# A change to a kernel

A Trainium2 kernel in raw Bass. Each change is traced through the code before it is run; then its result is given, and at the end why.

## The inputs

From the reference program:

~~~python
kernel_name = 'mk_flamingo_gated_d4_seqx_r8_b9ae39'
~~~

The reference program's inputs, by name, type and shape:

~~~text
x: float32 [8, 56, 128]
ctx_1024: float32 [8, 1500, 128]
mask_BxS2_ff1: float32 [8, 1500]
mask_BxS2_bk0: bool [8, 1500]
g_xattn: float32 [4]
g_ffn: float32 [4]
L0_xattn_wq: float32 [128, 128]
L0_xattn_wk: float32 [128, 128]
L0_xattn_wv: float32 [128, 128]
L0_xattn_ln_gamma: float32 [128]
L0_xattn_ln_beta: float32 [128]
L0_xattn_dense_w: float32 [128, 128]
L0_xattn_dense_b: float32 [128]
L0_ffn_w_gate: float32 [512, 128]
L0_ffn_w_up: float32 [512, 128]
L0_ffn_w_down: float32 [128, 512]
L1_xattn_q_w: float32 [128, 128]
L1_xattn_q_b: float32 [128]
L1_xattn_k_w: float32 [128, 128]
L1_xattn_k_b: float32 [128]
L1_xattn_v_w: float32 [128, 128]
L1_xattn_v_b: float32 [128]
L1_xattn_o_w: float32 [128, 128]
L1_xattn_o_b: float32 [128]
L1_ffn_router_w: float32 [16, 128]
L1_ffn_gate_up_w: float32 [16, 128, 256]
L1_ffn_down_w: float32 [16, 128, 128]
L1_ffn_shared_gate_w: float32 [256, 128]
L1_ffn_shared_up_w: float32 [256, 128]
L1_ffn_shared_down_w: float32 [128, 256]
L2_xattn_ln_x_w: float32 [128]
L2_xattn_ln_x_b: float32 [128]
L2_xattn_ln_l_w: float32 [128]
L2_xattn_ln_l_b: float32 [128]
L2_xattn_Wq: float32 [128, 512]
L2_xattn_Wkv: float32 [128, 1024]
L2_xattn_q_scale: float32 [64]
L2_xattn_k_scale: float32 [64]
L2_xattn_Wo: float32 [512, 128]
L2_xattn_ln_o_w: float32 [128]
L2_xattn_ln_o_b: float32 [128]
L2_ffn_w1: float32 [512, 128]
L2_ffn_b1: float32 [512]
L2_ffn_w2: float32 [128, 512]
L2_ffn_b2: float32 [128]
L2_ffn_gamma: float32 [128]
L2_ffn_beta: float32 [128]
L3_xattn_Wv: float32 [128, 128]
L3_xattn_Wk: float32 [128, 128]
L3_xattn_Wq: float32 [128, 128]
L3_xattn_Wo: float32 [128, 128]
L3_xattn_bo: float32 [128]
L3_ffn_gate_w: float32 [8, 128]
L3_ffn_gate_up_w: float32 [8, 1024, 128]
L3_ffn_down_w: float32 [8, 128, 512]
~~~

## The kernel

This version passes the check below. Parts that the changes do not touch are left out, as marked.

~~~python
from contextlib import ExitStack, contextmanager
import numpy as np
import concourse.bass as bass
from concourse import mybir
F32 = mybir.dt.float32
F16 = mybir.dt.float16
BF16 = mybir.dt.bfloat16
U8 = mybir.dt.uint8
ALU = mybir.AluOpType
ACT = mybir.ActivationFunctionType
AX = mybir.AxisListType
D = 128
B = 8
S = 56
N = B * S
NT = 4
# ... lines 17 to 21 left out
H16, HD16 = 16, 8
# ... lines 23 to 28 left out
NEG = -1e30
CST = {}
_at = 0
for _name, _n in (("ident", D), ("blk", D), ("causal", S), ("cosq", N), ("sinq", N), ("cosk", N), ("sink", N),
                  ("rot", D), ("mean", D), ("hmask", 16), ("numA", 3 * D), ("denA", 3 * D),
# ... lines 34 to 37 left out
def constants():
# ... lines 39 to 43 left out
    put("ident", np.eye(D))
    put("blk", f[:, None] // HD16 == f[None, :] // HD16)
    causal = np.where(np.arange(S)[None, :] > np.arange(64)[:, None], NEG, 0.0)
    put("causal", np.concatenate([causal, causal]))
    half = HD16 // 2
    freqs = np.float32(1.0) / np.float32(10000.0) ** (np.arange(half, dtype=np.float32) / np.float32(half))
    ang = np.tile(np.arange(S, dtype=np.float32), B)[None, :] * freqs[f % half][:, None]
    cos, sin = np.cos(ang), np.sin(ang)
    put("cosk", cos)
    put("sink", sin)
    put("cosq", cos * np.float32(HD16 ** -0.5))
    put("sinq", sin * np.float32(HD16 ** -0.5))
    rot = np.zeros((D, D))
    for i in f:
        if i % HD16 < half:
            rot[i + half, i] = -1.0
        else:
            rot[i - half, i] = 1.0
    put("rot", rot)
    put("mean", np.ones((D, D)))
    put("hmask", f[:, None] // HD16 == np.arange(16)[None, :])
    num_a, den_a = np.zeros((D, 3, D)), np.zeros((D, 3, D))
    num_b, den_b = np.zeros((D, 2, D)), np.zeros((D, 2, D))
    for g in range(4):
        for h in range(3):
            for d in range(HD16):
                num_a[32 * g + 8 * h + d, h, (3 * g + h) * 8 + d] = 1.0
                den_a[32 * g + 24, h, (3 * g + h) * 8 + d] = 1.0
    for g in range(2):
        for h in range(2):
            for d in range(HD16):
# ... lines 75 to 83 left out
    for g in range(4):
        for hh in range(4):
            for d in range(HD16):
# ... lines 87 to 90 left out
    pad = np.zeros((2, 8, C), np.float16)
    pad[0, 0] = 1.0
    return c, sel, pad
A_LOADS = 8
N_LOADS = 14
# ... lines 96 to 105 stand in the diff
class Chain:
    def __init__(self, eng, sem):
        self.eng, self.sem, self.n, self.turns = eng, sem, 0, None
    def step(self, ins):
        ins.then_inc(self.sem, 1)
        self.n += 1
    def sync(self):
        self.eng.wait_ge(self.sem, self.n if self.turns is None else self.turns + self.n)
    def link(self, ins):
        self.step(ins)
        self.sync()
    @contextmanager
    def loop(self, i, per_turn, turns):
        before = self.n
        self.turns = i * per_turn
        yield
        assert self.n - before == per_turn, self.n - before
        self.turns = None
        self.n = before + per_turn * turns
class Count:
    def __init__(self, eng, sem):
        self.eng, self.sem, self.n = eng, sem, 0
    def next(self, k=1):
        self.n += k
        self.eng.wait_ge(self.sem, self.n)
def a_uses(b):
    return 0 if isinstance(b, int) and b == 0 else 21 * b - 12
def build(nc, io, out):
    ctx = ExitStack()
    with ctx:
        def sb(name, shape, dt=F32):
            return ctx.enter_context(nc.sbuf_tensor(name, shape, dt))[tuple(slice(0, n) for n in shape)]
        def sem(name):
            return ctx.enter_context(nc.semaphore(name))
# ... lines 140 to 143 left out
        d_att = nc.dram_tensor("d_att", (B, H16, S, HD16), F32).ap()
# ... lines 145 to 147 left out
        ps = ctx.enter_context(nc.psum_tensor("ps", [128, 8, 512], F32))
        cst = sb("cst", [D, CST_N])
        sel = sb("sel", [D, 2, 4, D], F16)
        vec = sb("vec", [D, len(V128), D])
# ... lines 152 to 180 left out
        def cs(name, rows=D):
            a, b = CST[name]
            return cst[0:rows, a:b]
        ident = cs("ident")
        def spread(name, rows=TT, n=NT):
            return vec[0:rows, V128.index(name), :].unsqueeze(1).broadcast_to([rows, n, D])
        ARENA = 35100
        arena = sb("arena", [D, ARENA])
        at = [0]
        def carve(shape, dt=F32):
            n = int(np.prod(shape[1:]))
            words = n if dt == F32 else (n + 1) // 2
            a = arena[0:shape[0], at[0]:at[0] + words]
            at[0] += words
            assert at[0] <= ARENA, at[0]
            if dt != F32:
                a = a.bitcast(dt)
            if len(shape) == 2:
                return a
            names = "abcd"[:len(shape) - 1]
            return a.rearrange("p (" + " ".join(names) + ") -> p " + " ".join(names),
                               **dict(zip(names[1:], shape[2:])))
        c_in = [carve([KP, KT, D]) for _ in range(2)]
        cln = [carve([KP, KT, D]) for _ in range(2)]
        cT = [carve([D, KT, KP]) for _ in range(2)]
        clnT = [carve([D, 2, C], F16) for _ in range(2)]
# ... lines 207 to 211 left out
        k_hi = [carve([D, C], F16) for _ in range(2)]
        k_lo = [carve([D, C], F16) for _ in range(2)]
        v3 = [carve([KP, KT, 192]) for _ in range(2)]
# ... lines 215 to 218 left out
        at[0] = 0
# ... lines 220 to 223 left out
        xT2 = carve([D, N])
        xT3 = carve([D, N])
# ... lines 226 to 239 left out
        exs = [carve([D, N]) for _ in range(2)]
        core_end = at[0]
        kvm = carve([D, B, D])
        kvt = carve([D, B, D])
        ksm = carve([D, B, 16])
        at0 = carve([S, B, D])
        rd0 = carve([S, B, 16])
# ... lines 247 to 263 stand in the diff
        wts = carve([TT, NT, E1])
        l1_end = at[0]
        at[0] = core_end
        clnT_s = [carve([D, 2, CL], F16) for _ in range(2)]
        cln_s = [carve([KP, KT + 1, D + 1]) for _ in range(2)]
# ... lines 269 to 272 left out
        sscl = [carve([KP, N]) for _ in range(2)]
        pexp = [carve([KP, N]) for _ in range(2)]
# ... lines 275 to 277 left out
        at[0] = max(at[0], l1_end)
# ... lines 279 to 284 left out
        at[0] = core_end
        kst = [carve([D, 4, C], F16) for _ in range(2)]
        v3s = [carve([KP, KT, 192]) for _ in range(2)]
# ... lines 288 to 292 left out
        p3 = [carve([KP, 16, S]) for _ in range(2)]
# ... lines 294 to 300 left out
        at[0] = core_end
        h3 = [carve([D, 4, N]) for _ in range(2)]
# ... lines 303 to 322 left out
        rn_sq, rn_sd = sem("l2_key_squares"), sem("l2_key_norms")
        dve_s, pool_s, act_s = sem("dve_steps"), sem("pool_steps"), sem("act_steps")
        pe_passed = sem("tensor_waits_passed")
        operand, product = sem("operand_ready"), sem("product_ready")
        to_act, from_act = sem("act_input_ready"), sem("act_output_ready")
        ln_var, ln_rstd = sem("variance_ready"), sem("rstd_ready")
        ctx_done = sem("context_pass_done")
# ... lines 330 to 336 stand in the diff
        ex_ld = [sem(f"expert_loaded{i}") for i in range(2)]
        ex_gu, ex_act, ex_h = sem("expert_gate_up"), sem("expert_activated"), sem("expert_hidden")
        ex_dn, ex_w, ex_acc = sem("expert_down"), sem("expert_weighted"), sem("expert_added")
        ld_m = sem("layer_weights_loaded")
        st_m = sem("latents_stored")
# ... lines 342 to 346 left out
        l3_ld = [[sem(f"l3_keys_loaded{i}_{u}") for u in range(3)] for i in range(2)]
# ... lines 348 to 355 left out
        def batch(t, b):
            names = "abcd"[:len(t.shape) - 2]
            return t[bass.ds(b, 1)].rearrange("o p " + " ".join(names) + " -> (o p) " + " ".join(names))
        k3_in = d_k3.rearrange("n g e (s d) c -> n s (g e) d c", s=3)
        @block.sync
        def _(sp):
            def load_context(b, p):
                src = io["ctx"][bass.ds(b, 1)].rearrange("o (p j) d -> (o p) j d", j=KT)
# ... lines 364 to 367 left out
            first = [(ident, io["cst"][:, 0:D]), (w_l0[:, 0, :], io["L0_wk"]), (w_l0[:, 1, :], io["L0_wv"]),
                     (w_k3, io["L3_wkT"]), (w_v3, io["L3_wvT"]),
                     (em, io["mask"].rearrange("b (p j) -> p b j", j=KT)), (w_k2, io["L2_wk"]),
                     (vec[:, 0:n_first, :], io["vec"][0:n_first].unsqueeze(0).broadcast_to([D, n_first, D]))]
# ... lines 372 to 374 left out
            rest = [(wraw, io["wquant"]), (cst[:, D:CST_N], io["cst"][:, D:CST_N]),
                    (vec[:, n_first:, :], io["vec"][n_first:].unsqueeze(0)
                     .broadcast_to([D, len(V128) - n_first, D])),
                    (sel, io["sel"]), (kmask, io["kmask"].rearrange("b (p j) -> p b j", j=KT)),
                    (w_q0, io["L0_wq"]), (w_d0, io["L0_wd"]), (w_r3, io["L3_router"]), (w_q3, io["L3_wqT"]),
                    (w_o3, io["L3_woT"]), (qks, io["qks"].unsqueeze(0).broadcast_to([D, 2, HD8])),
                    (b1v, io["b1"].unsqueeze(0).broadcast_to([D, FF])),
                    (gates, io["gates"].unsqueeze(0).broadcast_to([D, 8])),
# ... lines 383 to 385 left out
            def store_results(b, p):
# ... lines 387 to 389 left out
                for s, part in enumerate((k_hi[p], k_lo[p], k_hi[p])):
                    sp.dma_start(k3_in[bass.ds(b, 1), s].rearrange("o h d c -> (o h) d c"), part).then_inc(st[p], 16)
# ... lines 392 to 395 left out
            with sp.Fori(0, B // 2 - 1) as i:
# ... lines 397 to 406 left out
            for e in range(2):
                sp.dma_start(c56[S * e:S * e + S], io["ctx"].rearrange("(t e) s d -> e s t d", e=2)[e, 0:S])\
                    .then_inc(l1_ld, 16)
            sp.dma_start(w_l1, io["L1_w"]).then_inc(l1_ld, 16)
            sp.dma_start(w_col1, io["L1_cols"]).then_inc(l1_ld, 16)
            sp.dma_start(w_r1, io["L1_router"]).then_inc(l1_ld, 16)
# ... lines 413 to 419 left out
            sp.wait_ge(l0_att, 1)
# ... lines 421 to 435 left out
            def load_keys2(b, p):
                sp.dma_start(clnT_s[p][:, :, 0:C], batch(d_clnT, b)).then_inc(l2_ld[p], 16)
                sp.dma_start(clnT_s[p][:, :, C:CL], d_latT[:, :, bass.ds(b * S, S)]).then_inc(l2_ld[p], 16)
# ... lines 439 to 441 left out
                sp.dma_start(cln_s[p][0:S, KT, 0:D], d_lat[bass.ds(b * S, S), :]).then_inc(l2_ld[p], 16)
            for b in range(2):
                load_keys2(b, b)
            sp.wait_ge(ln_rstd, RSTD["latent_k"])
# ... lines 446 to 454 left out
            def load_keys3(b, p, u):
                src = d_k3[bass.ds(b, 1)].rearrange("o g e r c -> (o e) r g c")
                at = 500 * u
# ... lines 458 to 465 left out
            for p in range(2):
                for hh in range(4):
                    sp.dma_start(kst[p][32 * hh:32 * hh + 8],
                                 io["pad"][min(hh, 1)].unsqueeze(1).broadcast_to([8, 4, C])).then_inc(l3_pad, 16)
# ... lines 470 to 494 left out
        def _(pe):
            op = Count(pe, operand)
            def transposes(src, k):
                for t in range(NT):
                    last = pe.transpose(ps[0:D, k, TT * t:TT * t + TT], src[:, t, :], ident[0:TT, 0:TT])
                last.then_inc(product, 1)
            def by_tokens(srcT, w, k, cols=D):
# ... lines 502 to 504 left out
                mm.then_inc(product, 1)
# ... lines 506 to 525 left out
            def context(b, p, loads, first=False):
# ... lines 527 to 535 left out
                for u in range(3):
                    k = bank_a(b, u)
                    for j in range(4):
                        mm = pe.transpose(ps[0:D, k, KP * j:KP * j + KP], c_in[p][:, 4 * u + j, :],
                                          ident[0:KP, 0:KP])
# ... lines 541 to 563 left out
                if first:
                    pe.wait_ge(wsum_in, 1)
                    pe.matmul(ps[0:D, 7, 0:5], cs("mean"), mw, start=True, stop=True).then_inc(wsum, 1)
# ... lines 567 to 569 left out
                for u in range(3):
                    k = bank_d(6 + u)
                    for j in range(4):
                        mm = pe.transpose(ps[0:D, k, KP * j:KP * j + KP], cln[p][:, 4 * u + j, :],
                                          ident[0:KP, 0:KP])
                    mm.then_inc(d_full, 1)
            context(0, 0, 1, first=True)
            with pe.Fori(0, B // 2 - 1) as i:
# ... lines 578 to 583 left out
            for b in range(B):
                mm = pe.transpose(ps[0:D, b // 4, D * (b % 4):D * (b % 4) + D], kv_all[:, b, 0:D], ident)
            mm.then_inc(product, 1)
            op.next()
            for b in range(B):
                mm = pe.matmul(ps[0:D, 2 + b // 4, D * (b % 4):D * (b % 4) + D], kvt[:, b, :], w_l0[:, 1, :],
                               start=True, stop=True)
            mm.then_inc(product, 1)
# ... lines 592 to 596 left out
            transposes(y2, 4)
            op.next()
            for b in range(B):
                pe.matmul(ps[0:S, 6 + b // 4, D * (b % 4):D * (b % 4) + D], xT[:, S * b:S * b + S], kvm[:, b, :],
                          start=True, stop=True)
# ... lines 602 to 607 stand in the diff
            by_tokens(xT2, w_d0[:, :], 0)
            def quantised_ffn(first, n_first, second):
                op.next()
                zps = ps[0:D, 0, 0:256].bitcast(BF16)
                for t in range(NT):
                    mm = pe.transpose(zps[:, TT * t:TT * t + TT], zq[:, t, :], ident_h[0:TT, 0:TT])
                mm.then_inc(product, 1)
# ... lines 615 to 619 left out
                mm.then_inc(product, 1)
# ... lines 621 to 626 left out
                mm.then_inc(product, 1)
                op.next()
                for t in range(NT):
                    for c in range(4):
                        mm = pe.matmul(ps[0:TT, 2, D * t:D * t + D], hqT[:, c, TT * t:TT * t + TT],
                                       wquant[:, second, D * c:D * c + D], start=(c == 0), stop=(c == 3))
# ... lines 633 to 677 stand in the diff
                r, c = 64 * (h % 2), h // 2
                pe.matmul(ps[0:D, 6 + h % 2, D * c:D * c + D], w_vT2[r:r + 64, c, :], w_o2[r:r + 64, c, :],
                          start=True, stop=True)
            op.next()
            transposes(z, 0)
# ... lines 683 to 693 left out
            def expert1(turn, s, more=True):
# ... lines 695 to 700 left out
                for t in range(NT):
                    mm = pe.matmul(ps[0:TT, 6 + s % 2, D * t:D * t + D],
                                   (xT2, xT3)[s % 2][:, TT * t:TT * t + TT], w1(s % G1, s // G1 % 2, 2),
# ... lines 704 to 706 left out
            with pe.Fori(0, E1 // (2 * G1) - 1) as i:
# ... lines 708 to 714 left out
            for w in (w_q2, w_k2):
# ... lines 716 to 718 left out
                mm.then_inc(product, 1)
            op.next()
            for c in range(4):
                for t in range(NT):
                    mm = pe.transpose(ps[0:D, c, TT * t:TT * t + TT], big[:, t, D * c:D * c + D],
                                      ident[0:TT, 0:TT])
            mm.then_inc(product, 1)
            op.next()
            for h in range(H8):
                mm = pe.matmul(ps[0:D, (4 + h) % 8, 0:N], w_kT2[:, h // 2, :], qT2[:, h, :], start=True, stop=True)
                if h % 4 == 3:
                    mm.then_inc(product, 1)
            op.next()
            def sim2(b, p, t):
                rows, cols = (KP, KP * t) if t < KT else (S, C)
                pe.wait_ge(l2_sc, (KT + 1) * b + t + 1)
                if t == KT:
                    pe.nop().then_inc(pe_passed, 1)
                for n, (a, q) in enumerate(((0, 0), (0, 1), (1, 0))):
                    mm = pe.matmul(ps[0:rows, (t + p) % 2, 0:N].rearrange("p (h q) -> p h q", h=H8),
                                   clnT_s[p][:, a, cols:cols + rows], qtT[:, q, :, bass.ds(b * S, S)],
# ... lines 740 to 776 left out
            mm.then_inc(product, 1)
# ... lines 778 to 781 left out
            pe.matmul(ps[0:D, 1, 0:N], w_q3[:, :], xT, start=True, stop=True).then_inc(product, 1)
# ... lines 783 to 786 left out
            mm.then_inc(product, 1)
# ... lines 788 to 858 left out
            mm.then_inc(product, 1)
# ... lines 860 to 892 left out
        def _(act):
            act.nop().then_inc(a_free, 3)
            act.nop().then_inc(l2_p, 2)
            act.nop().then_inc(l3_p, 2)
# ... lines 897 to 909 left out
            def context(b, p, loads, first=False, more=True):
                for u in range(3):
                    k = bank_a(b, u)
                    act.copy(cT[p][:, 4 * u:4 * u + 4, :].rearrange("p j n -> p (j n)"), ps[0:D, k, 0:4 * KP])\
# ... lines 914 to 917 left out
                for u in range(3):
                    act.wait_ge(d_full, 9 * b + u + 1)
                    act.copy(k_hi[p][:, 500 * u:500 * u + 500], ps[0:D, 3 + u, 0:500]).then_inc(k_hi_ready, 1)
                act.wait_ge(l0_kn, b + 1)
                for u in range(6):
# ... lines 923 to 926 left out
                    act.copy(kraw[:, 2 * u:2 * u + 2, :], src[:, :, 0, :]).then_inc(a_free, 1)
# ... lines 928 to 931 left out
                for u in range(3):
# ... lines 933 to 935 left out
                    act.copy(dst[:, :, 0:128].rearrange("p j (g c) -> p j g c", c=32)[:, :, :, 0:24],
                             src[:, :, 0:96].rearrange("p j (g c) -> p j g c", c=24))
                    act.copy(dst[:, :, 128:192].rearrange("p j (g c) -> p j g c", c=32)[:, :, :, 0:16],
# ... lines 939 to 944 left out
                for u in range(3):
                    act.wait_ge(d_full, 9 * b + 6 + u + 1)
                    act.copy(clnT[p][:, 0, 500 * u:500 * u + 500], ps[0:D, 3 + u, 0:500]).then_inc(cln_hi, 1)
            context(0, 0, 1, first=True)
            with act.Fori(0, B // 2 - 1) as i:
# ... lines 950 to 953 left out
            act.wait_ge(rn_sq, 1)
            rn_flat = rn[:, :, :, :].rearrange("p b t h -> p (b t h)")
            act.activation(rn_flat, rn_flat, ACT.Sqrt).then_inc(rn_sd, 1)
            act.wait_ge(ld_w, N_LOADS * 16)
            act.activation(tg[:, :], gates[:, :], ACT.Tanh).then_inc(from_act, 1)
# ... lines 959 to 969 stand in the diff
                for p in range(2):
                    act.wait_ge(ex_gu, 2 * i + p + 1)
                    act.activation(exs[p], ps[0:D, 2 + 2 * p, 0:N], ACT.Silu).then_inc(ex_act, 1)
            act.wait_ge(product, PRODUCT["latent_q"])
            for t in range(NT):
# ... lines 975 to 977 left out
            act.wait_ge(product, PRODUCT["latent_k"])
            for t in range(NT):
                act.activation(big3[:, t, :], ps[0:TT, 4 + t, :], ACT.Square).then_inc(from_act, 1)
            act.wait_ge(product, PRODUCT["latent_qT"])
            act.wait_ge(l2_zero, 1)
            act.copy(qT2[64:D, 1::2, :], ps[64:D, 0:4, 0:N]).then_inc(from_act, 1)
            for half in range(2):
                act.wait_ge(product, PRODUCT["queries2"] + half)
                for h in range(4 * half, 4 * half + 4):
                    act.copy(qtT[:, 0, h, :], ps[0:D, (4 + h) % 8, 0:N]).then_inc(qt_hi, 1)
            with act.Fori(0, B // 2) as i:
                for p in range(2):
                    b = 2 * i + p
                    for t in range(KT + 1):
# ... lines 992 to 995 left out
                        bias = kbias[:, bass.ds(b, 1), t] if t < KT else lbias[0:S, :]
                        act.activation(pexp[(t + p) % 2][0:rows], sscl[(t + p) % 2][0:rows], ACT.Exp, bias=bias)\
# ... lines 998 to 1001 left out
            with act.Fori(0, B // 2) as i:
                for p in range(2):
                    b = 2 * i + p
                    for t in range(KT):
# ... lines 1006 to 1008 left out
                        act.activation(p3[t % 2].rearrange("p (k h) q -> p k (h q)", k=2),
                                       ps[0:KP, 2 * (t % 2):2 * (t % 2) + 2, 0:8 * S], ACT.Exp).then_inc(l3_p, 1)
            act.wait_ge(to_act, 7)
            act.activation(sm8[:, 0], sm8[:, 7], ACT.Exp).then_inc(from_act, 1)
            with act.Fori(0, E3 // 2) as i:
# ... lines 1014 to 1018 left out
        def _(pool):
            for p in range(2):
                pool.nop().then_inc(st[p], 96)
            pool.nop().then_inc(ex_acc, 2)
# ... lines 1023 to 1031 left out
            with pool.Fori(0, B // 2) as i, ch.loop(i, 2 * 4, B // 2):
                for p in range(2):
                    b = 2 * i + p
                    pool.wait_ge(c_hat, b + 1)
                    ch.link(pool.tensor_tensor(cln[p], cln[p], spread("L2_xw", KP, KT), ALU.mult))
                    pool.tensor_tensor(cln[p], cln[p], spread("L2_xb", KP, KT), ALU.add).then_inc(c_lned, 1)
                    pool.wait_ge(l0_w, b + 1)
                    pool.wait_ge(acc_full, b + 1)
                    ch.step(pool.tensor_copy(rhs0[:, :, D:D + 1], em[:, bass.ds(b, 1), :].rearrange("p o j -> p (o j)")
                                             .unsqueeze(2)))
                    ch.step(pool.tensor_copy(rhs0[:, :, D + 1:D + 2], em2[:, bass.ds(b, 1), :]
                                             .rearrange("p o j -> p (o j)").unsqueeze(2)))
                    pool.tensor_tensor(rhs0[:, :, 0:D], c_in[p], sm[:, 11, 0:KT].unsqueeze(2)
                                       .broadcast_to([KP, KT, D]), ALU.mult).then_inc(l0_rhs, 1)
                    pool.wait_ge(l0_kn, b + 2)
                    ch.link(pool.tensor_tensor(kn, kn, spread("L0_g", KP, KT), ALU.mult))
                    pool.tensor_tensor(kn, kn, spread("L0_b", KP, KT), ALU.add).then_inc(l0_kaff, 1)
            rs = [0]
            def rsqrt(n=1):
                for _ in range(n):
# ... lines 1052 to 1060 stand in the diff
            rsqrt()
            ch.link(pool.memset(y2, 0.0))
            with pool.Fori(0, E1 // 2) as i:
                for p in range(2):
                    e = 2 * i + p
                    pool.wait_ge(ex_acc, e + 2)
                    add_expert(e, p)
            rsqrt(2)
# ... lines 1069 to 1072 left out
            rsqrt()
            rsqrt(2)
            rsqrt()
            pool.wait_ge(l3_free, 2)
            with pool.Fori(0, B) as b:
                pool.tensor_tensor(qst3[:, bass.ds(b, 1)].rearrange("p o g h q -> p (o g) h q"),
                                   q3[:, :, bass.ds(b * S, S)].unsqueeze(2).broadcast_to([D, 4, 4, S]),
                                   gm4.unsqueeze(1).unsqueeze(3).broadcast_to([D, 4, 4, S]), ALU.mult)\
                    .then_inc(l3_q, 1)
            rsqrt()
            ch.link(pool.memset(y2, 0.0))
            with pool.Fori(0, E3 // 2) as i:
# ... lines 1085 to 1089 left out
        def _(dve):
            ch = Chain(dve, dve_s)
            product_in, act_in = Count(dve, product), Count(dve, from_act)
            rstd_in = Count(dve, ln_rstd)
            def tt(out, a, b, op):
                return dve.tensor_tensor(out, a, b, op)
            def over(col, shape):
                return col.unsqueeze(2).broadcast_to(shape)
            def signal(s, after=None):
                ch.sync()
                if after:
                    dve.wait_ge(operand, after)
                dve.nop().then_inc(s, 1)
            def layernorm(src, dst, eps, gain=None, bias=None):
# ... lines 1104 to 1109 left out
                dve.tensor_scalar(lnve, lnmv[:, :, 1], eps, None, ALU.add).then_inc(ln_var, 1)
                rstd_in.next()
                for t in range(NT):
                    ch.step(dve.tensor_scalar(dst[:, t, :], src[:, t, :], lnmv[:, t, 0:1], lnrs[:, t:t + 1],
                                              ALU.subtract, ALU.mult))
                ch.sync()
                if gain:
                    ch.link(tt(dst, dst, spread(gain), ALU.mult))
                    ch.link(tt(dst, dst, spread(bias), ALU.add))
            def residual(k, src):
                ch.link(dve.scalar_tensor_tensor(x[:, :, :], src, tg[0:TT, k:k + 1], x[:, :, :],
                                                 ALU.mult, ALU.add))
            def turned(dst, k):
                product_in.next()
                dve.tensor_copy(dst, ps[0:D, k, 0:N]).then_inc(operand, 1)
            def quantise(src, tmp, dst, scales):
                width = src.shape[2]
                ch.link(dve.tensor_reduce(acol[:, 0, :], src, AX.X, ALU.max, apply_absolute_value=True))
                ch.link(dve.tensor_scalar(acol[:, 0, :], acol[:, 0, :], 1e-5, None, ALU.max))
                ch.link(dve.reciprocal(acol[:, 1, :], acol[:, 0, :]))
# ... lines 1130 to 1135 left out
                dve.tensor_scalar(dst, tmp, -128.0, 127.0, ALU.max, ALU.min).then_inc(operand, 1)
            dve.nop().then_inc(d_free, 3)
            dve.nop().then_inc(sq_used, SQ)
            dve.nop().then_inc(acc_used, 2)
            dve.nop().then_inc(l0_kn, 1)
            dve.nop().then_inc(l2_sc, 2)
            dve.nop().then_inc(l2_done, 1)
            dve.nop().then_inc(l2_pv, 2)
            dve.nop().then_inc(l3_mxd, 3)
            dve.nop().then_inc(l3_pv, 2)
            dve.nop().then_inc(l3_o, 1)
            dve.nop().then_inc(ex_h, 1)
            dve.nop().then_inc(ex_w, 2)
            dve.nop().then_inc(acc_full, 1)
# ... lines 1150 to 1157 left out
            def scales_and_masks():
                dve.wait_ge(ld_w, N_LOADS * 16)
                dve.tensor_reduce(mw, wraw, AX.X, ALU.add, apply_absolute_value=True).then_inc(wsum_in, 1)
# ... lines 1161 to 1187 left out
            def statistics(b, p, loads):
# ... lines 1189 to 1193 left out
                ch.step(tt(sm[:, 0, 0:n], stat[:, :, 1], stat[:, :, 4], ALU.add))
                ch.step(tt(sm[:, 1, 0:n], stat[:, :, 1], stat[:, :, 4], ALU.subtract))
                ch.link(tt(sm[:, 2, 0:n], stat[:, :, 2], stat[:, :, 5], ALU.add))
                ch.step(dve.tensor_scalar(sm[:, 2, 0:n], sm[:, 2, 0:n], 1.0 / D, 1e-5, ALU.mult, ALU.add))
                ch.step(dve.tensor_scalar(sm[:, 3, 0:n], sm[:, 0, 0:n], 0.5, None, ALU.mult))
                ch.link(tt(sm[:, 1, 0:n], sm[:, 1, 0:n], sm[:, 1, 0:n], ALU.mult))
                dve.scalar_tensor_tensor(sm[:, 4, 0:n], sm[:, 1, 0:n], 0.25, sm[:, 2, 0:n],
                                         ALU.mult, ALU.add).then_inc(c_var, 1)
            def context(b, p, loads, first=False, more=True):
                n = KT
                dve.wait_ge(c_sd, b + 1)
                ch.link(dve.reciprocal(sm[:, 6, 0:n], sm[:, 5, 0:n]))
                dve.wait_ge(st[p], 96 * loads)
                for j in range(KT):
                    ins = dve.tensor_scalar(cln[p][:, j, :], c_in[p][:, j, :], sm[:, 3, j:j + 1],
                                            sm[:, 6, j:j + 1], ALU.subtract, ALU.mult)
                    if j < KT - 1:
                        ch.step(ins)
                ins.then_inc(c_hat, 1)
                if not first:
                    l0_take(b - 1, 1 - p)
                for u in range(3):
                    dve.wait_ge(k_hi_ready, 3 * b + u + 1)
                    tt(k_lo[p][:, 500 * u:500 * u + 500], ps[0:D, 3 + u, 0:500],
                       k_hi[p][:, 500 * u:500 * u + 500], ALU.subtract).then_inc(d_free, 1)
                dve.wait_ge(a_free, a_uses(b) + 3 + 9)
                ch.link(dve.tensor_reduce(sm[:, 10, :].rearrange("p (j a) -> p j a", a=2), sq0, AX.X, ALU.add))
                dve.tensor_scalar(sm[:, 7, :], sm[:, 10, :], 1.0 / D, 1e-6, ALU.mult, ALU.add)\
                    .then_inc(l0_var, 1)
                dve.wait_ge(l0_sd, b + 1)
                ch.link(dve.reciprocal(sm[:, 9, :], sm[:, 8, :]))
                r = sm[:, 9, :].rearrange("p (j a) -> p j a", a=2)
                tt(sm[:, 11, 0:n], r[:, :, 1], em2[:, bass.ds(b, 1), :].rearrange("p o j -> p (o j)"), ALU.mult)\
                    .then_inc(l0_w, 1)
                tt(kn, kraw, r[:, :, 0:1].broadcast_to([KP, KT, D]), ALU.mult).then_inc(l0_kn, 1)
# ... lines 1229 to 1235 left out
                dve.tensor_scalar(kpr, kn, 0.0, 1e-6, ALU.max, ALU.add).then_inc(l0_kp, 1)
                for u in range(3):
                    dve.wait_ge(cln_hi, 3 * b + u + 1)
                    tt(clnT[p][:, 1, 500 * u:500 * u + 500], ps[0:D, 3 + u, 0:500],
                       clnT[p][:, 0, 500 * u:500 * u + 500], ALU.subtract).then_inc(d_free, 1)
            statistics(0, 0, 1)
            context(0, 0, 1, first=True)
            with dve.Fori(0, B // 2 - 1) as i, ch.loop(i, 2 * 32, B // 2 - 1):
# ... lines 1244 to 1250 left out
            rn_flat = rn[:, :, :, :].rearrange("p b t h -> p (b t h)")
            dve.tensor_scalar(rn_flat, rn_flat, 1e-24, None, ALU.max).then_inc(rn_sq, 1)
            dve.nop().then_inc(ctx_done, 1)
            dve.nop().then_inc(operand, 1)
            for p in range(2):
                dve.wait_ge(st[p], 96 * (B // 2 + 1))
            ch.link(dve.memset(nhalf, -0.5))
            layernorm(x, z, 1e-5)
            product_in.next()
# ... lines 1260 to 1267 stand in the diff
                ch.step(dve.scalar_tensor_tensor(kvm[:, b, :], spread("L0_b", D, 1)[:, 0, :], kv_all[:, b, D + 1:D + 2],
                                                 kvm[:, b, :], ALU.mult, ALU.add))
            ch.sync()
            blk = cs("blk").unsqueeze(1).broadcast_to([D, B, D])
            ch.step(tt(kvm, kvm, blk, ALU.mult))
            ch.step(tt(ksm, cs("hmask").unsqueeze(1).broadcast_to([D, B, 16]),
                       kv_all[:, :, D:D + 1].broadcast_to([D, B, 16]), ALU.mult))
            turned(xT, 4)
            product_in.next()
            ch.link(dve.tensor_copy(y.rearrange("p t n -> p (t n)"), ps[0:TT, 5, :]))
            layernorm(y, y2, 1e-6, "L0_g", "L0_b")
            dve.tensor_scalar(y2, y2, 0.0, 1e-6, ALU.max, ALU.add).then_inc(operand, 1)
            turned(xT, 4)
            product_in.next()
            ch.link(dve.tensor_scalar(rd0, ps[0:S, 5, 0:D].rearrange("p (b h) -> p b h", b=B), 1e-6, None, ALU.add))
# ... lines 1283 to 1288 stand in the diff
            layernorm(y, y, 1e-6, "L0_g", "L0_b")
            act_in.next()
            residual(0, y)
            layernorm(x, z, 1e-5)
            quantise(z, y, zq, ((2, 0), (3, 1)))
            product_in.next()
            dve.tensor_copy(zqT, ps[0:D, 0, 0:256].bitcast(BF16)[:, 0:N]).then_inc(operand, 1)
            product_in.next()
# ... lines 1297 to 1301 left out
            def down(scale_row, bias=None):
                for c in range(4):
                    if c == 0:
                        product_in.next()
                    ins = dve.tensor_copy(hqT[:, c, :], ps[0:D, c // 2, 256 * (c % 2):256 * (c % 2) + 256]
                                          .bitcast(BF16)[:, 0:N])
                    if c < 3:
                        ch.step(ins)
                ins.then_inc(operand, 1)
                product_in.next()
                for t in range(NT):
                    src = ps[0:TT, 2, D * t:D * t + D]
                    if bias:
                        ch.step(dve.scalar_tensor_tensor(y[:, t, :], src, acol[:, scale_row, t:t + 1],
                                                         spread(bias)[:, t, :], ALU.mult, ALU.add))
                    else:
                        ch.step(dve.tensor_scalar(y[:, t, :], src, acol[:, scale_row, t:t + 1], None, ALU.mult))
                ch.sync()
# ... lines 1320 to 1370 stand in the diff
            def top2(v, n, low):
                rank = cs("rank", TT)[:, 0:n].unsqueeze(1).broadcast_to([TT, NT, n])
                for k in range(2):
                    src = v[:, k]
                    ch.link(dve.tensor_reduce(acol[:, 0, :], src, AX.X, ALU.max))
                    ch.link(tt(v[:, 2], src, over(acol[:, 0, :], [TT, NT, n]), ALU.is_equal))
                    ch.link(tt(v[:, 2], v[:, 2], rank, ALU.mult))
                    ch.link(dve.tensor_reduce(acol[:, 1, :], v[:, 2], AX.X, ALU.max))
                    ch.link(tt(v[:, 3 + k], v[:, 2], over(acol[:, 1, :], [TT, NT, n]), ALU.is_equal))
                    if k == 0:
                        ch.link(dve.scalar_tensor_tensor(v[:, 1], v[:, 3], low, src, ALU.mult, ALU.add))
                ch.link(tt(v[:, 5], v[:, 3], v[:, 4], ALU.add))
            layernorm(x, z, 1e-5)
            signal(operand)
            turned(xT, 0)
            product_in.next()
# ... lines 1387 to 1397 left out
            def hidden1(e, p):
                dve.wait_ge(ex_act, e + 1)
                tt((xT2, xT3)[p], ps[0:D, 3 + 2 * p, 0:N], exs[p], ALU.mult).then_inc(ex_h, 1)
            def weigh(e, p, weight, first):
                dve.wait_ge(ex_dn, first + e + 1)
                dve.wait_ge(ex_acc, first + e + 1)
                tt(big[:, :, D * p:D * p + D], ps[0:TT, 6 + p, :].rearrange("p (t n) -> p t n", t=NT),
                   weight.broadcast_to([TT, NT, D]), ALU.mult).then_inc(ex_w, 1)
            hidden1(0, 0)
            with dve.Fori(0, E1 // 2 - 1) as i:
                for p in range(2):
                    e = 2 * i + p
                    hidden1(e + 1, 1 - p)
                    weigh(e, p, wts[:, :, bass.ds(e, 1)], 0)
# ... lines 1412 to 1418 left out
            dve.nop().then_inc(lat_ready, 1)
            dve.nop().then_inc(operand, 1)
            for p in range(2):
                ch.step(dve.memset(cln_s[p][:, :, D:D + 1], 1.0))
            product_in.next()
            dve.tensor_copy(xT, ps[0:D, 0, 0:N]).then_inc(operand, 1)
            dve.wait_ge(operand, OPERAND["latentsT"])
            ch.link(dve.tensor_copy(latT[:, 0, :], xT))
            ch.step(tt(latT[:, 1, :], xT, latT[:, 0, :], ALU.subtract))
            signal(lat_ready)
            product_in.next()
            act_in.next(4)
            ch.link(dve.tensor_reduce(qss[:, 0, :], big2.rearrange("p t (h d) -> p (t h) d", h=H8), AX.X, ALU.add))
            dve.tensor_scalar(qss[:, 0, :], qss[:, 0, :], 1e-24, None, ALU.max).then_inc(to_act, 1)
            act_in.next()
            ch.link(dve.reciprocal(qss[:, 2, :], qss[:, 2, :]))
            bigf = big.rearrange("p t (h d) -> p (t h) d", h=H8)
            tt(bigf, ps[0:TT, 0:4, :].rearrange("p t (h d) -> p (t h) d", h=H8),
               over(qss[:, 2, :], [TT, NT * H8, HD8]), ALU.mult).then_inc(operand, 1)
            product_in.next(2)
# ... lines 1439 to 1449 left out
            def scale2(b, p, t):
# ... lines 1451 to 1456 left out
                tt(sscl[(t + p) % 2][0:rows].rearrange("p (h q) -> p h q", h=H8),
                   ps[0:rows, (t + p) % 2, 0:N].rearrange("p (h q) -> p h q", h=H8),
                   over(norm, [rows, H8, S]), ALU.mult).then_inc(l2_sc, 1)
# ... lines 1460 to 1499 left out
            dve.tensor_copy(zqT, ps[0:D, 0, 0:256].bitcast(BF16)[:, 0:N]).then_inc(operand, 1)
            product_in.next()
            for t in range(NT):
                dve.scalar_tensor_tensor(big[:, t, :], ps[0:TT, t, :], acol[:, 2, t:t + 1], b1v[0:TT, :],
                                         ALU.mult, ALU.add).then_inc(to_act, 1)
# ... lines 1505 to 1514 left out
            tt(q_lo, xT2, q_hi, ALU.subtract).then_inc(operand, 1)
# ... lines 1516 to 1518 left out
            def maxima(bn):
# ... lines 1520 to 1528 left out
                for half in range(2):
                    dve.tensor_copy(qst3[0:1, bass.ds(bn, 1), 2 * half:2 * half + 2]
                                    .rearrange("p o g h q -> p (o g h q)"),
                                    ps[32 * half:32 * half + 1, MAX_BANKS[0], 0:4 * TT]).then_inc(l3_row, 1)
# ... lines 1533 to 1548 left out
            tt(xT2, ps[0:D, 0, 0:N], xT3, ALU.mult).then_inc(operand, 1)
# ... lines 1550 to 1558 left out
            tt(sm8[:, 7], logits, over(acol[:, 5, :], [TT, NT, E3]), ALU.subtract).then_inc(to_act, 1)
# ... lines 1560 to 1579 left out
            dve.nop().then_inc(out_ready, 1)
# ... lines 1581 to 1642 left out
~~~

## The check

Each version is built for the chip and then run in the instruction-level simulator with its race detector on. The run must end, and the outputs must be finite and agree with the reference within bounds. A version can fail by a data race, a semaphore race, a deadlock, NaN or inf, wrong values, a read of memory that it has not written, or a refusal by the build. The simulator fills memory that was never written with NaN and refuses most reads of bytes that still belong to an earlier tile.

## Change 1, to the kernel above

~~~diff
--- before.py
+++ after.py
@@ -96,10 +96,10 @@
 L1_LOADS = 5
 SQ = 6
 G1 = 3
-PRODUCT = {"ffn0_in": 10, "latent_q": 23, "latent_k": 24, "latent_qT": 25, "queries2": 26}
+PRODUCT = {"ffn0_in": 13, "latent_q": 23, "latent_k": 24, "latent_qT": 25, "queries2": 26}
 RSTD = {"latent_k": 9}
 MAX_BANKS = (4, 5, 7)
-OPERAND = {"kvt": 2, "k": 13, "latentsT": 21}
+OPERAND = {"kvt": 2, "latentsT": 21}
 V128 = ["L0_g", "L0_b", "L2_xw", "L2_xb", "L0_db", "L1_vb", "L1_ob", "L2_lw", "L2_lb", "L2_ow", "L2_ob",
         "L2f_b2", "L2f_g", "L2f_be", "L3_bo"]
 V64 = ["qs", "ks"]
@@ -247,17 +247,15 @@
         c56 = carve([TT, NT, D])
         c56T = carve([D, N])
         k1T = carve([D, N])
-        q1T = carve([D, N])
-        v1 = carve([S, B, D])
+        q1T = carve([D, N + 8])
+        v1 = carve([S, B, H16, HD16 + 1])
         w_l1 = carve([D, 4, D])
         w_col1 = carve([D, 2])
-        kblk = carve([D, 2, 16, S])
-        qst = carve([D, 2, 64])
-        v1s = carve([S, 2, D])
-        sc1 = carve([D, 16, S])
-        pr1 = carve([D, 16, S])
+        kblk = [carve([D, 2, 16, S]) for _ in range(2)]
+        sc1 = [carve([D, 16, S]) for _ in range(2)]
+        pr1 = [carve([D, 16, S]) for _ in range(2)]
         pT1 = carve([S, 16, D])
-        m1 = carve([D, 3, 16])
+        m1 = carve([D, 2, 16])
         o1 = carve([D, D])
         w_r1 = carve([D, 16])
         sm16 = carve([TT, 8, NT, 16])
@@ -330,7 +328,8 @@
         l0_att = sem("l0_attention_ready")
         l0_st, l0_ld = sem("l0_attention_stored"), sem("l0_attention_loaded")
         l1_ld = sem("l1_loaded")
-        l1_kq, l1_s, l1_m = sem("l1_operands"), sem("l1_scores"), sem("l1_shifted")
+        l1_k, l1_sr = sem("l1_keys_ready"), sem("l1_scores_read")
+        l1_kq, l1_s, l1_m = sem("l1_key_blocks"), sem("l1_scores"), sem("l1_shifted")
         l1_p, l1_t, l1_pt = sem("l1_probs"), sem("l1_probs_transposed"), sem("l1_probsT_ready")
         l1_o, l1_on, l1_ot = sem("l1_out"), sem("l1_out_normalised"), sem("l1_out_transposed")
         l1_done = sem("l1_pair_done")
@@ -602,6 +601,17 @@
                 mm = pe.matmul(ps[0:S, 5, 16 * b:16 * b + 16], xT[:, S * b:S * b + S], ksm[:, b, :],
                                start=True, stop=True)
             mm.then_inc(product, 1)
+            pe.wait_ge(l1_ld, L1_LOADS * 16)
+            transposes(c56, 0)
+            op.next()
+            pe.matmul(ps[0:D, 1, 0:N], w_l1[:, 1, :], c56T, start=True, stop=True).then_inc(product, 1)
+            op.next()
+            pe.matmul(ps[0:D, 2, 0:N], cs("rot"), k1T, start=True, stop=True)
+            pe.wait_ge(l0_att, 1)
+            for b in range(B):
+                mm = pe.matmul(ps[0:S, 6 + b // 4, D * (b % 4):D * (b % 4) + D], c56T[:, S * b:S * b + S],
+                               w_l1[:, 2, :], start=True, stop=True)
+            mm.then_inc(product, 1)
             pe.wait_ge(l0_ld, 16)
             transposes(y2, 4)
             op.next()
@@ -633,45 +643,53 @@
                 mm.then_inc(product, 1)
             pe.wait_ge(w_ready, 1)
             quantised_ffn(0, 2, 2)
-            pe.wait_ge(l1_ld, L1_LOADS * 16)
-            transposes(c56, 0)
-            op.next()
-            pe.matmul(ps[0:D, 1, 0:N], w_l1[:, 1, :], c56T, start=True, stop=True).then_inc(product, 1)
-            op.next()
-            pe.matmul(ps[0:D, 2, 0:N], cs("rot"), k1T, start=True, stop=True)
-            for b in range(B):
-                mm = pe.matmul(ps[0:S, 3 + b // 4, D * (b % 4):D * (b % 4) + D], c56T[:, S * b:S * b + S],
-                               w_l1[:, 2, :], start=True, stop=True)
-            mm.then_inc(product, 1)
             op.next()
             transposes(z, 0)
             op.next()
             pe.matmul(ps[0:D, 1, 0:N], w_l1[:, 0, :], xT, start=True, stop=True).then_inc(product, 1)
             op.next()
-            pe.matmul(ps[0:D, 2, 0:N], cs("rot"), q1T, start=True, stop=True).then_inc(product, 1)
-            with pe.Fori(0, NT) as i:
+            pe.matmul(ps[0:D, 2, 0:N], cs("rot"), q1T[:, 0:N], start=True, stop=True).then_inc(product, 1)
+            op.next()
+            def scores1(i):
                 pe.wait_ge(l1_kq, i + 1)
+                if i:
+                    pe.wait_ge(l1_sr, i)
                 for e in range(2):
+                    at = (2 * i + e) * S
                     for half in range(2):
-                        mm = pe.matmul(ps[64 * e:64 * e + 64, half, 0:8 * S], qst[:, e, :],
-                                       kblk[:, e, 8 * half:8 * half + 8, :].rearrange("p h s -> p (h s)"),
+                        mm = pe.matmul(ps[64 * e:64 * e + 64, half, 0:8 * S], q1T[:, at:at + 64],
+                                       kblk[i % 2][:, e, 8 * half:8 * half + 8, :].rearrange("p h s -> p (h s)"),
                                        start=True, stop=True)
                 mm.then_inc(l1_s, 1)
+            def turn_probs1(i):
                 pe.wait_ge(l1_p, i + 1)
-                pe.nop().then_inc(pe_passed, 1)
                 for h in range(16):
-                    mm = pe.transpose(ps[0:S, 2 + h // 4, D * (h % 4):D * (h % 4) + D], pr1[:, h, :], ident)
+                    mm = pe.transpose(ps[0:S, 2 + h // 4, D * (h % 4):D * (h % 4) + D], pr1[i % 2][:, h, :], ident)
                 mm.then_inc(l1_t, 1)
+            def out1(i):
                 pe.wait_ge(l1_pt, i + 1)
-                pe.nop().then_inc(pe_passed, 1)
+                if i:
+                    pe.wait_ge(l1_on, i)
                 for e in range(2):
                     for h in range(16):
-                        mm = pe.matmul(ps[64 * e:64 * e + 64, 6, 8 * h:8 * h + 8], pT1[:, h, 64 * e:64 * e + 64],
-                                       v1s[:, e, 8 * h:8 * h + 8], start=True, stop=True)
+                        mm = pe.matmul(ps[64 * e:64 * e + 64, 6, 9 * h:9 * h + 9], pT1[:, h, 64 * e:64 * e + 64],
+                                       v1[:, 2 * i + e, h, :], start=True, stop=True)
                 mm.then_inc(l1_o, 1)
+            def turn_out1(i):
                 pe.wait_ge(l1_on, i + 1)
+                if i:
+                    pe.wait_ge(l1_done, i)
                 pe.transpose(ps[0:D, 7, 0:D], o1, ident).then_inc(l1_ot, 1)
-            op.next()
+            scores1(0)
+            for i in range(1, NT + 1):
+                if i < NT:
+                    scores1(i)
+                if i > 1:
+                    turn_out1(i - 2)
+                turn_probs1(i - 1)
+                out1(i - 1)
+            turn_out1(NT - 1)
+            pe.wait_ge(l1_done, NT)
             by_tokens(xT2, w_l1[:, 3, :], 0)
             pe.wait_ge(ld_m, 5 * 16)
             for h in range(H8):
@@ -959,11 +977,23 @@
             act.wait_ge(product, PRODUCT["ffn0_in"])
             for t in range(NT):
                 act.activation(big[:, t, :], ps[0:TT, t, :], ACT.Silu, scale=acol[:, 2, t:t + 1]).then_inc(from_act, 1)
-            with act.Fori(0, NT) as i:
+            def heads_joined1(i):
+                act.wait_ge(l1_ot, i + 1)
+                act.copy(xT2[:, 2 * i * S:2 * (i + 1) * S].rearrange("p (e s) -> p e s", e=2),
+                         ps[0:D, 7, 0:D].rearrange("p (e s) -> p e s", e=2)[:, :, 0:S]).then_inc(l1_done, 1)
+            for i in range(NT):
                 act.wait_ge(l1_m, i + 1)
-                act.activation(pr1, sc1, ACT.Exp).then_inc(l1_p, 1)
+                if i > 1:
+                    act.wait_ge(l1_t, i - 1)
+                act.activation(pr1[i % 2], sc1[i % 2], ACT.Exp).then_inc(l1_p, 1)
+                if i > 1:
+                    heads_joined1(i - 2)
                 act.wait_ge(l1_t, i + 1)
+                if i:
+                    act.wait_ge(l1_o, i)
                 act.copy(pT1.rearrange("p (k h) n -> p k (h n)", k=4), ps[0:S, 2:6, :]).then_inc(l1_pt, 1)
+            heads_joined1(NT - 2)
+            heads_joined1(NT - 1)
             act.wait_ge(to_act, 1)
             act.activation(sm16[:, 6], sm16[:, 0], ACT.Sigmoid).then_inc(from_act, 1)
             with act.Fori(0, E1 // 2) as i:
@@ -1052,9 +1082,25 @@
                     rs[0] += 1
                     pool.wait_ge(ln_var, rs[0])
                     pool.tensor_tensor(lnrs, lnve, nhalf[0:TT, 0:NT], ALU.pow).then_inc(ln_rstd, 1)
-            rsqrt(3)
+            rsqrt(2)
+            def key_blocks(i):
+                for e in range(2):
+                    at = (2 * i + e) * S
+                    ins = pool.tensor_tensor(kblk[i % 2][:, e], k1T[:, at:at + S].unsqueeze(1)
+                                             .broadcast_to([D, 16, S]), cs("hmask").unsqueeze(2)
+                                             .broadcast_to([D, 16, S]), ALU.mult)
+                    if e == 0:
+                        ch.link(ins)
+                ins.then_inc(l1_kq, 1)
+            pool.wait_ge(l1_k, 1)
+            key_blocks(0)
+            key_blocks(1)
             rsqrt()
             rsqrt()
+            rsqrt()
+            for i in range(2, NT):
+                pool.wait_ge(l1_s, i - 1)
+                key_blocks(i)
             def add_expert(e, p):
                 pool.wait_ge(ex_w, e + 3)
                 pool.tensor_tensor(y2, y2, big[:, :, D * p:D * p + D], ALU.add).then_inc(ex_acc, 1)
@@ -1260,8 +1306,6 @@
             dve.tensor_copy(kvt.rearrange("p b n -> p (b n)"), ps[0:D, 0:2, :].rearrange("p k n -> p (k n)"))\
                 .then_inc(operand, 1)
             signal(operand, after=OPERAND["kvt"])
-            dve.wait_ge(rn_sd, 1)
-            ch.link(dve.reciprocal(rn_flat, rn_flat))
             product_in.next()
             ch.link(tt(kvm, ps[0:D, 2:4, :].rearrange("p k (b n) -> p (k b) n", b=4), spread("L0_g", D, B), ALU.mult))
             for b in range(B):
@@ -1283,6 +1327,20 @@
             ch.link(dve.reciprocal(rd0, rd0))
             tt(at0.rearrange("p b (h e) -> p (b h) e", h=16), ps[0:S, 6:8, :].rearrange("p k (h e) -> p (k h) e", e=8),
                over(rd0.rearrange("p b h -> p (b h)"), [S, D, 8]), ALU.mult).then_inc(l0_att, 1)
+            turned(c56T, 0)
+            product_in.next()
+            dve.tensor_scalar(k1T, ps[0:D, 1, 0:N], w_col1[:, 1:2], None, ALU.add).then_inc(operand, 1)
+            product_in.next()
+            ch.step(tt(xT3, ps[0:D, 2, 0:N], cs("sink"), ALU.mult))
+            ch.link(tt(k1T, k1T, cs("cosk"), ALU.mult))
+            tt(k1T, k1T, xT3, ALU.add).then_inc(l1_k, 1)
+            for k in range(2):
+                ch.step(tt(v1[:, 4 * k:4 * k + 4, :, 0:HD16],
+                           ps[0:S, 6 + k, :].rearrange("p (b h d) -> p b h d", b=4, h=H16),
+                           vec[0:S, V128.index("L1_vb"), :].rearrange("p (h d) -> p h d", h=H16).unsqueeze(1)
+                           .broadcast_to([S, 4, H16, HD16]), ALU.add))
+            ch.step(dve.memset(v1[:, :, :, HD16:HD16 + 1], 1.0))
+            ch.step(dve.memset(q1T[:, N:N + 8], 0.0))
             turned(xT2, 4)
             product_in.next()
             ch.link(tt(y, ps[0:TT, 0, :].rearrange("p (t n) -> p t n", t=NT), spread("L0_db"), ALU.add))
@@ -1320,51 +1378,43 @@
             quantise(big2, big3, hq, ((4, 2),))
             down(4)
             residual(4, y)
-            turned(c56T, 0)
-            product_in.next()
-            dve.tensor_scalar(k1T, ps[0:D, 1, 0:N], w_col1[:, 1:2], None, ALU.add).then_inc(operand, 1)
             layernorm(x, z, 1e-5)
-            signal(operand, after=OPERAND["k"])
-            product_in.next()
-            ch.step(tt(xT3, ps[0:D, 2, 0:N], cs("sink"), ALU.mult))
-            ch.step(tt(k1T, k1T, cs("cosk"), ALU.mult))
-            ch.step(tt(v1, ps[0:S, 3:5, :].rearrange("p k (b n) -> p (k b) n", b=4), spread("L1_vb", S, B), ALU.add))
-            ch.sync()
-            ch.step(tt(k1T, k1T, xT3, ALU.add))
-            ch.step(dve.memset(qst, 0.0))
+            signal(operand)
             turned(xT, 0)
             product_in.next()
-            dve.tensor_scalar(q1T, ps[0:D, 1, 0:N], w_col1[:, 0:1], None, ALU.add).then_inc(operand, 1)
-            ch.sync()
+            q1 = q1T[:, 0:N]
+            dve.tensor_scalar(q1, ps[0:D, 1, 0:N], w_col1[:, 0:1], None, ALU.add).then_inc(operand, 1)
             product_in.next()
             ch.step(tt(xT3, ps[0:D, 2, 0:N], cs("sinq"), ALU.mult))
-            ch.link(tt(q1T, q1T, cs("cosq"), ALU.mult))
-            ch.link(tt(q1T, q1T, xT3, ALU.add))
-            with dve.Fori(0, NT) as i, ch.loop(i, 9, NT):
-                for e in range(2):
-                    ch.step(tt(kblk[:, e], k1T[:, bass.ds((2 * i + e) * S, S)].unsqueeze(1).broadcast_to([D, 16, S]),
-                               over(cs("hmask"), [D, 16, S]), ALU.mult))
-                ch.step(dve.tensor_copy(qst[:, :, 0:S],
-                                        q1T[:, bass.ds(2 * i * S, 2 * S)].rearrange("p (e s) -> p e s", e=2)))
-                ch.sync()
-                dve.tensor_copy(v1s, v1[:, bass.ds(2 * i, 2), :]).then_inc(l1_kq, 1)
+            ch.link(tt(q1, q1, cs("cosq"), ALU.mult))
+            tt(q1, q1, xT3, ALU.add).then_inc(operand, 1)
+            def shift1(i):
+                sc = sc1[i % 2]
                 dve.wait_ge(l1_s, i + 1)
-                ch.link(tt(sc1.rearrange("p (k h) s -> p k h s", k=2),
-                           ps[:, 0:2, 0:8 * S].rearrange("p k (h s) -> p k h s", h=8),
-                           cs("causal").unsqueeze(1).unsqueeze(1).broadcast_to([D, 2, 8, S]), ALU.add))
-                ch.link(dve.tensor_reduce(m1[:, 0, :], sc1, AX.X, ALU.max))
-                tt(sc1, sc1, over(m1[:, 0, :], [D, 16, S]), ALU.subtract).then_inc(l1_m, 1)
-                dve.wait_ge(l1_p, i + 1)
-                ch.link(dve.tensor_reduce(m1[:, 1, :], pr1, AX.X, ALU.add))
-                ch.link(dve.reciprocal(m1[:, 2, :], m1[:, 1, :]))
+                if i > 1:
+                    dve.wait_ge(l1_p, i - 1)
+                tt(sc.rearrange("p (k h) s -> p k h s", k=2), ps[:, 0:2, 0:8 * S]
+                   .rearrange("p k (h s) -> p k h s", h=8),
+                   cs("causal").unsqueeze(1).unsqueeze(1).broadcast_to([D, 2, 8, S]), ALU.add).then_inc(l1_sr, 1)
+                dve.wait_ge(l1_sr, i + 1)
+                ch.link(dve.tensor_reduce(m1[:, 0, :], sc, AX.X, ALU.max))
+                tt(sc, sc, over(m1[:, 0, :], [D, 16, S]), ALU.subtract).then_inc(l1_m, 1)
+            def normalise1(i):
                 dve.wait_ge(l1_o, i + 1)
-                tt(o1.rearrange("p (h d) -> p h d", h=16), ps[:, 6, 0:D].rearrange("p (h d) -> p h d", h=16),
-                   over(m1[:, 2, :], [D, 16, 8]), ALU.mult).then_inc(l1_on, 1)
-                dve.wait_ge(l1_ot, i + 1)
-                ch.link(dve.tensor_copy(xT2[:, bass.ds(2 * i * S, 2 * S)].rearrange("p (e s) -> p e s", e=2),
-                                        ps[0:D, 7, 0:D].rearrange("p (e s) -> p e s", e=2)[:, :, 0:S]))
-                ch.link(dve.tensor_copy(m1[:, 1, :], m1[:, 2, :]))
-            signal(operand)
+                if i:
+                    dve.wait_ge(l1_ot, i)
+                src = ps[:, 6, 0:H16 * (HD16 + 1)].rearrange("p (h d) -> p h d", h=H16)
+                ch.link(dve.reciprocal(m1[:, 1, :], src[:, :, HD16]))
+                tt(o1.rearrange("p (h d) -> p h d", h=H16), src[:, :, 0:HD16],
+                   over(m1[:, 1, :], [D, H16, HD16]), ALU.mult).then_inc(l1_on, 1)
+            shift1(0)
+            for i in range(1, NT):
+                shift1(i)
+                if i == 1:
+                    dve.wait_ge(rn_sd, 1)
+                    ch.step(dve.reciprocal(rn_flat, rn_flat))
+                normalise1(i - 1)
+            normalise1(NT - 1)
             product_in.next()
             ch.link(tt(y, ps[0:TT, 0, :].rearrange("p (t n) -> p t n", t=NT), spread("L1_ob"), ALU.add))
             residual(1, y)
~~~

### Trace

1. Hunks in order.
 - `PRODUCT["ffn0_in"]` goes from 10 to 13; `OPERAND["k"]` goes.
 - Arena: `q1T` gains 8 columns; `v1` becomes `[S, B, 16, 9]`; `kblk`, `sc1`, `pr1` become pairs; `qst`, `v1s` go; `m1` shrinks.
 - Semaphores `l1_k` and `l1_sr` are new, and `l1_done` gets users.
 - PE: the `c56` transposes, the key matmul, its rotation and the value matmuls move ahead of `l0_ld`, values now in banks 6 and 7. The pair loop is unrolled and skewed.
 - ACT: unrolled loop, plus the copy from bank 7 into `xT2`.
 - Pool: builds the key blocks.
 - DVE: keys and values move early, the `rn` reciprocal moves late, and the loop becomes `shift1`/`normalise1`.

2. Counts. Three products now come before the Silu input, so 10+3=13 agrees. No product is added overall, so 23 to 26 stand. For `operand`, the old layer gave `c56T`, `k1T`, signal, `xT`, `q1T`, signal: six. The new one gives `c56T`, `k1T` early, then signal, `xT`, `q1`, rotated `q1`: six. PE has two early `op.next()` and four later ones, also six, so `latentsT` 21 holds. `signal(operand)` lost its `after`. A nop's increment could overtake an engine's, but the last engine increment before it (the `hqT` copy in `down`) is followed by `product_in.next()`, which PE can meet only after its own `op.next()`. It is ordered.

3. Space. Word growth: 8 + 128 + 1792 - 128 - 256 + 896 + 896 - 16 = 3320. The printed layer-1 carves from `kvm` to `sm16` come to 16762 words, but carves ahead of `core_end`, the value of `E1` in `wts` and several other carves are left out, so the total against 35100 cannot be formed.

4. Early PE block. Does it overwrite a bank still being read? Bank 0 was read by the `kvt` copy, whose `operand` increment PE took. Bank 1 likewise. Bank 2 was read into `kvm` with `ch.link`, ahead of `turned(xT, 4)`; the rotation comes after the `op.next()` for `k1T`, a later DVE instruction. Banks 6 and 7 were read by the `at0` product, and `pe.wait_ge(l0_att, 1)` stands before the value matmuls. The inputs come under `l1_ld` 80: two `c56` loads and three weights, all issued on SP before its printed `sp.wait_ge(l0_att, 1)`. No cycle arises.

5. DVE early block. `turned(c56T, 0)`, then `k1T` with `operand`, then the product after rotation and values. `xT3` is stepped, `k1T` is linked, so the sum that raises `l1_k` sees both. PE's read of `k1T` is over because the later value matmul carries the product, and the tensor engine page has matmuls complete in program order. The `v1` writes fill columns 0..7 of each head, and the memset fills column 8; the memset of `q1T[:, N:N+8]` fills 448..455. Each `v1` sum has one PSUM input, which the Trainium skill's PSUM page allows. All are steps on the chain, synchronised before the query `operand` increments that PE takes. The next PE writes to banks 6 and 7 come after PE has taken later DVE increments, so these reads are finished.

6. Pool order. DVE does layernorms 1 (`x`) and 2 (`y`) before it raises `l1_k`; Pool serves `rsqrt(2)`, then waits `l1_k` 1. Blocks 0 and 1 follow, then three rsqrts: the attention normalisation, the FFN one and the layer-1 one. The old total was 3+1+1=5 and the new one 2+3=5. Could Pool sit in `key_blocks(2)` while DVE needs an rsqrt? It waits `l1_s` 1, and DVE's next layernorm comes after the pair loop. Operands are SBUF only, legal on Pool. `hmask` was loaded before DVE's work that led to `l1_k`.

7. Score slices. `at = (2i+e)*56`; first 0..63, last 392..455, within 456. Rows 56..63 of each half carry a neighbour's query or the zeros: finite. The `[:, :, 0:S]` in `heads_joined1` drops them. `causal` has 64 rows per half, and column 0 is never masked, so every sum is positive.

8. First trips. PE: `scores1(0)` wants `l1_kq` 1, fills banks 0,1, `l1_s`=1. `scores1(1)` wants `l1_kq` 2 and `l1_sr` 1, which DVE raises on the completed PSUM read. `turn_probs1(0)` wants `l1_p` 1, `out1(0)` wants `l1_pt` 1. DVE meanwhile: `shift1(0)`, `shift1(1)` on the other `sc1`, then `rn_sd`, then `normalise1(0)` on `l1_o` 1. ACT: exp 0, `l1_t` 1, copy, exp 1. None waits on something behind itself.

9. Middle trip, i=2. `scores1(2)` wants `l1_kq` 3 (Pool after `l1_s` 1, so `kblk[0]` is read out) and `l1_sr` 2. `turn_out1(0)` wants `l1_on` 1. `turn_probs1(1)` rewrites banks 2..5; PE passed `l1_pt` 1 in `out1(0)`, so ACT's read ended. `out1(1)` wants `l1_pt` 2 and `l1_on` 1, so bank 6 is free. ACT's second `pT1` copy waits `l1_o` 1. `shift1(2)` reuses `sc1[0]` after `l1_p` 1; exp 2 reuses `pr1[0]` after `l1_t` 1; `normalise1(1)` reuses `o1` after `l1_ot` 1.

10. Last trips. ACT i=2 joins pair 0 on `l1_ot` 1, raised in PE trip 2, before it waits `l1_t` 3. PE trip 3: `turn_out1(1)` wants `l1_on` 2 and `l1_done` 1, both available, then `l1_p` 3, already raised before the join. ACT i=3 joins pair 1 on `l1_ot` 2, raised ahead of `turn_probs1(2)`. PE trip 4 wants `l1_on` 3, `l1_done` 2, `l1_p` 4; then `out1(3)` wants `l1_pt` 4, whose copy needs `l1_t` 4 and `l1_o` 3. `turn_out1(3)` wants `l1_on` 4 and `l1_done` 3, raised after `l1_ot` 3. Every wait is met.

11. After the loop. `pe.wait_ge(l1_done, NT)` replaces the signal, so `xT2` is complete; it also follows DVE's last read of banks 0,1 through `l1_m`. The second write of `xT3` comes after its early reader on the same in-order DVE queue and after PE round trips.

12. Other moved or removed things. `rn` is first printed as needed in layer 2, after the new reciprocal; its chain step is synchronised by the next link. The removed `pe_passed` nops: no printed line waits on that semaphore; a hidden waiter cannot be judged. Each new semaphore has one incrementing engine, so no wait is met by mixed increments.

13. `normalise1`: the reciprocal reads column 8 of each nine in bank 6, linked before `o1`; 144 columns fit one bank, and each matmul is its own group with `start=True`, nothing accumulating across. The denominator is the sum of the same probabilities as before.

14. Weighing: no printed race, cycle or bad value was found. The riskiest new access is PE's early write of banks 6 and 7, closed by `pe.wait_ge(l0_att, 1)`. Remaining doubt lies in the arena total and unseen lines. The forecast is a pass.

Verdict before the run: it passes the check (chance of passing: 84 in 100).

### Result

The version passed the check.

## Why change 1 passed

A near version was refused by the build:

~~~text
AssertionError: matmul output free dimension mismatch: expected 456 (rhs free dimension), but got 448
  line 1690, in kernel: build(nc, aps, out)
  line 493, in build: @block.tensor
  line 651, in _: pe.matmul(ps[0:D, 2, 0:N], cs("rot"), q1T, start=True, stop=True).then_inc(product, 1)
~~~

From that version to this one:

~~~diff
--- before.py
+++ after.py
@@ -649,5 +649,5 @@
             pe.matmul(ps[0:D, 1, 0:N], w_l1[:, 0, :], xT, start=True, stop=True).then_inc(product, 1)
             op.next()
-            pe.matmul(ps[0:D, 2, 0:N], cs("rot"), q1T, start=True, stop=True).then_inc(product, 1)
+            pe.matmul(ps[0:D, 2, 0:N], cs("rot"), q1T[:, 0:N], start=True, stop=True).then_inc(product, 1)
             op.next()
             def scores1(i):
~~~

The easiest break is the widened query buffer. `q1T = carve([D, N + 8])` makes it 456 columns, because `q1T[:, at:at + 64]` reads 64 columns from starts 0, 56, ..., 392, and the last slice ends at 456. Columns 448 to 455 hold no query and are zeroed by `dve.memset(q1T[:, N:N + 8], 0.0)`.

Every other user must still see 448 columns. The rotation writes `ps[0:D, 2, 0:N]`, so its moving operand is cut: `pe.matmul(ps[0:D, 2, 0:N], cs("rot"), q1T[:, 0:N], ...)`. DVE works through `q1 = q1T[:, 0:N]`, which matches `cs("cosq")`.

The near version differs only in passing the bare `q1T`. Its message gives "expected 456 (rhs free dimension), but got 448", which is N + 8 against N. The deciding rule, from the message, is that a matmul's output free size must equal the free size of its rhs (FP8 DoubleRow aside). 456 fp32 columns would still fit one 512-column bank, so the bank limit on the PSUM page is not what failed.

The skewed pair loop holds too: for pair 2 `pe.wait_ge(l1_sr, i)` needs 2 before banks 0 and 1 are rewritten, and `pe.wait_ge(l1_on, i)` guards bank 6.

On a chip. No chip run of this version is shown, and a pass in the simulator leaves that open.

The trace in hindsight. The forecast was right. Steps 8 to 10 carried it by tracing the pair loop's semaphores through the first, middle and last trips. Step 7 checked the score slices up to column 455 but not the rotation matmul, which is the other PE reader of the widened `q1T` and where the near version failed. The pass settles the arena total left open in step 3 and, for the simulator, the hidden `pe_passed` waiter of step 12. Step 12's first use of `rn` and step 3's total rested on left-out lines.

To carry over. When a buffer is padded so that one reader may overrun its last slice, check that every other operand using its bare name is cut to the old width, above all a matmul's rhs against its output, and that the padding is written before it is read.
